# A change to a kernel

A Trainium2 kernel in raw Bass. Each change is traced through the code before it is run; then its result is given, and at the end why.

## The inputs

From the reference program:

~~~python
kernel_name = 'mk_dlrm_tower_d1_rec_r8_39d510'
~~~

The reference program's inputs, by name, type and shape:

~~~text
r_dense_features: float32 [512, 128]
ids: int32 [512, 26]
tbl_0: float32 [1250, 128]
tbl_1: float32 [1000, 128]
tbl_2: float32 [1000, 128]
tbl_3: float32 [125000, 128]
tbl_4: float32 [1250, 128]
tbl_5: float32 [12500, 128]
tbl_6: float32 [1250, 128]
tbl_7: float32 [12500, 128]
tbl_8: float32 [1250, 128]
tbl_9: float32 [1250, 128]
tbl_10: float32 [1250, 128]
tbl_11: float32 [1250, 128]
tbl_12: float32 [1000, 128]
tbl_13: float32 [1000, 128]
tbl_14: float32 [1000, 128]
tbl_15: float32 [12500, 128]
tbl_16: float32 [1250, 128]
tbl_17: float32 [1250, 128]
tbl_18: float32 [1000, 128]
tbl_19: float32 [1000, 128]
tbl_20: float32 [1250, 128]
tbl_21: float32 [12500, 128]
tbl_22: float32 [12500, 128]
tbl_23: float32 [12500, 128]
tbl_24: float32 [1000, 128]
tbl_25: float32 [1000, 128]
W_top1: float32 [607, 512]
b_top1: float32 [512]
W_top2: float32 [512, 256]
b_top2: float32 [256]
W_top3: float32 [256, 1]
~~~

## The kernel

This version passes the check below.

~~~python
from contextlib import ExitStack
import concourse.bass as bass
from concourse import mybir
F32 = mybir.dt.float32
F32R = mybir.dt.float32r
I32 = mybir.dt.int32
U32 = mybir.dt.uint32
ALU = mybir.AluOpType
ACT = mybir.ActivationFunctionType
def bass_dlrm_tower(nc, ids, dense, tables, small_ids, small_tables, w1_pairs, w1_dense, w2, params, out):
    P = 128
    B, D = dense.shape
    NT = len(tables)
    NL = len(small_tables)
    F = NT + NL + 1
    TILES = B // P
    SLOT = 32
    NS = P // SLOT
    NQ = P // NS
    HALF = (F - 1) // 2
    KP = w1_pairs.shape[0]
    NKP = w1_pairs.shape[1]
    H1 = w1_pairs.shape[2]
    H2 = w2.shape[2]
    J1, J2 = H1 // P, H2 // P
    GF = 4
    groups = [list(range(a, min(a + GF, NT))) for a in range(0, NT, GF)]
    NG = len(groups)
    QC = 8
    NCH = NQ // QC
    QB = 4
    KR = 125
    LK = [tbl.shape[0] // KR for tbl in small_tables]
    LKMAX = max(LK)
    RAW, OH = 3, 8
    WARM = 14
    assert LK[0] - 1 <= OH
    assert all(k * KR == tbl.shape[0] for k, tbl in zip(LK, small_tables))
    def onehots_before(i):
        return sum(k - 1 for k in LK[:i])
    with ExitStack() as ctx:
        def sb(name, shape, dt=F32):
            return ctx.enter_context(nc.sbuf_tensor(name, shape, dt))
        def psum(name, shape):
            return ctx.enter_context(nc.psum_tensor(name, shape, F32))
        def sem(name):
            return ctx.enter_context(nc.semaphore(name))
        ids_sb = sb("ids_sb", [P, TILES, NT], I32)
        x_sb = sb("x_sb", [P, TILES, D])
        rows = sb("rows", [P, 2, NT, D])
        small_ids_sb = sb("small_ids_sb", [P, RAW, B], I32)
        table_sb = sb("table_sb", [P, RAW, LKMAX, D])
        table_hi = sb("table_hi", [P, 2, LKMAX, D], F32R)
        table_lo = sb("table_lo", [P, 2, LKMAX, D], F32R)
        onehot = sb("onehot", [P, OH, B], F32R)
        distance = sb("distance", [P, B])
        onehot_act = sb("onehot_act", [P, 2, B], F32R)
        neg_row_no = sb("neg_row_no", [P, len(set(LK)), LKMAX])
        one = sb("one", [P, 1])
        row_no_i = sb("row_no_i", [P, len(set(LK)), LKMAX], I32)
        row_no = sb("row_no", [P, len(set(LK)), LKMAX])
        ident = sb("ident", [P, P])
        featT = sb("featT", [P, TILES, NQ, NS, SLOT])
        xT = sb("xT", [P, TILES, P])
        gram = sb("gram", [P, 2, NQ, F])
        gramT = sb("gramT", [P, 2, F + HALF, SLOT])
        pairs = sb("pairs", [P, 2, F, HALF])
        pairsT = sb("pairsT", [P, 2, NKP, P])
        w1p_sb = sb("w1p_sb", [P, NKP, H1])
        w1d_sb = sb("w1d_sb", [P, 2, H1])
        w1x = sb("w1x", [P, H1])
        w2_sb = sb("w2_sb", [P, J1, H2])
        par_sb = sb("par_sb", [P, J1 + J2 + J2])
        h1T = sb("h1T", [P, 2, J1, P])
        h2T = sb("h2T", [P, 2, J2, P])
        y_sb = sb("y_sb", [1, P, TILES])
        tr_ps = psum("tr_ps", [P, 2, GF, P])
        gram_ps = psum("gram_ps", [P, 2, 2, 512])
        mlp_ps = psum("mlp_ps", [P, 2, 512])
        ids_in, x_in, w1p_in, w1d_in, w2_in, par_in = map(sem, (
            "ids_in", "x_in", "w1p_in", "w1d_in", "w2_in", "par_in"))
        rows_in = [[sem(f"rows_in_{t}_{g}") for g in range(NG)] for t in range(TILES)]
        ident_zero, ident_ready, pad_zero = sem("ident_zero"), sem("ident_ready"), sem("pad_zero")
        w1x_ready = sem("w1x_ready")
        table_in = [sem(f"table_in_{i}") for i in range(NL)]
        small_ids_in = [sem(f"small_ids_in_{i}") for i in range(NL)]
        iota_done, row_no_ready = sem("iota_done"), sem("row_no_ready")
        hi_ready, lo_ready, onehot_made = sem("hi_ready"), sem("lo_ready"), sem("onehot_made")
        one_ready, distance_made, act_onehot_made = sem("one_ready"), sem("distance_made"), sem("act_onehot_made")
        onehot_used, lookup_stored = sem("onehot_used"), sem("lookup_stored")
        tr_done = sem("tr_done")
        tr_stored = sem("tr_stored")
        gram_done = sem("gram_done")
        diag_act, diag_dve = sem("diag_act"), sem("diag_dve")
        gramT_ready, pairs_ready = sem("gramT_ready"), sem("pairs_ready")
        pairsT_done, pairsT_ready = sem("pairsT_done"), sem("pairsT_ready")
        h1_done, h1_ready = sem("h1_done"), sem("h1_ready")
        h2_done, h2_ready = sem("h2_done"), sem("h2_ready")
        y_done, y_ready, y_out = sem("y_done"), sem("y_ready"), sem("y_out")
        LAST = TILES - 1
        def h1_block(t, j):
            if t == LAST:
                return (tr_ps[:, 0, 0, :], tr_ps[:, 1, 0, :], gram_ps[:, 0, 0, 0:P], gram_ps[:, 0, 1, 0:P])[j]
            return mlp_ps[:, j % 2, (j // 2) * P:(j // 2 + 1) * P]
        def pairs_block(t, c):
            if t == LAST:
                return (mlp_ps[0:KP, 1, 0:P], gram_ps[0:KP, 1, 0, 0:P], gram_ps[0:KP, 1, 1, 0:P])[c]
            return mlp_ps[0:KP, 1, c * P:(c + 1) * P]
        def turn(t, g):
            return 1 + t * NG + g
        slot_ends = {LAST - 2: (NG - 2, NG - 2, NG, NG), LAST - 1: (1, NG - 2, NG - 1, NG)}
        def turns_in(t, slot):
            ends = (0,) + slot_ends.get(t, (NG, NG, NG, NG))
            return [g for g in range(ends[slot], ends[slot + 1]) if t < LAST and turn(t + 1, g) > NL]
        block = ctx.enter_context(nc.Block())
        @block.sync
        def _(sp):
            def small_table(i):
                if i >= RAW:
                    sp.wait_ge(lo_ready, i - RAW + 1)
                    sp.wait_ge(onehot_made, onehots_before(i - RAW + 1))
                    sp.wait_ge(act_onehot_made, i - RAW + 1)
                every = bass.AP(small_ids.tensor, small_ids[i:i + 1, :].offset, [[0, P], [1, B]])
                sp.dma_start(small_ids_sb[:, i % RAW, :], every).then_inc(small_ids_in[i], 16)
                src = small_tables[i].rearrange("(p k) d -> p k d", p=KR)
                for part in (slice(0, KR // 16 * 16), slice(KR // 16 * 16, KR)):
                    sp.dma_start(table_sb[part, i % RAW, 0:LK[i], :], src[part]).then_inc(table_in[i], 16)
            sp.dma_start(ids_sb[:, :, :], ids.rearrange("(p t) f -> p t f", t=TILES)).then_inc(ids_in, 16)
            small_table(0)
            small_table(1)
            sp.dma_start(x_sb[:, :, :], dense.rearrange("(p t) d -> p t d", t=TILES)).then_inc(x_in, 16)
            for i in range(2, NL):
                small_table(i)
            sp.dma_start(par_sb[:, :], params).then_inc(par_in, 16)
            sp.dma_start(w1d_sb[:, :, :], w1_dense).then_inc(w1d_in, 16)
            sp.dma_start(w1p_sb[0:KP, :, :], w1_pairs).then_inc(w1p_in, 16)
            sp.dma_start(w2_sb[:, :, :], w2).then_inc(w2_in, 16)
            sp.wait_ge(y_ready, TILES)
            sp.dma_start(out.rearrange("(a p t) o -> a p (t o)", a=1, t=TILES), y_sb[:, :, :]).then_inc(y_out, 16)
            sp.wait_ge(y_out, 16)
        @block.gpsimd
        def _(pool):
            nc.gpsimd.memset(ident[:, :], 0.0).then_inc(ident_zero, 1)
            pool.wait_ge(ident_zero, 1)
            nc.gpsimd.affine_select(out=ident[:, :], in_=ident[:, :], compare_op=ALU.not_equal, fill=1.0,
                                    base=0, pattern=[[-1, P]], channel_multiplier=1).then_inc(ident_ready, 1)
            for m, n in enumerate(sorted(set(LK))):
                last = nc.gpsimd.iota(row_no_i[:, m, :], pattern=[[1, LKMAX]], base=0, channel_multiplier=n)
            last.then_inc(iota_done, 1)
            pool.wait_ge(ids_in, 16)
            for t in range(TILES):
                for g, fs in enumerate(groups):
                    if t >= 2:
                        pool.wait_ge(tr_done, turn(t - 2, g) + 1)
                    for f in fs:
                        pool.indirect_dma_start(
                            out=rows[:, t % 2, f, :], out_offset=None, in_=tables[f][:, :],
                            in_offset=bass.IndirectOffsetOnAxis(ap=ids_sb[:, t, f:f + 1].bitcast(U32), axis=0),
                        ).then_inc(rows_in[t][g], 16)
        def store_features(copy, t, g, n):
            fs = groups[g]
            src = tr_ps[:, n % 2, 0:len(fs), :].rearrange("d f (s q) -> d f s q", s=NS)
            dst = featT[:, t, :, :, 1 + fs[0]:2 + fs[-1]].rearrange("d q s f -> d f s q")
            return copy(dst, src)
        def store_diagonal(copy, t, c, s):
            src = gram_ps[SLOT * s:SLOT * (s + 1), (t * NCH + c) % 2, :, 0:QB * NS * F]
            src = src.rearrange("p b (q r g) -> p b q r g", q=QB, r=NS)[:, :, :, s, :]
            dst = gram[SLOT * s:SLOT * (s + 1), t % 2, c * QC:(c + 1) * QC, :]
            return copy(dst.rearrange("p (b q) g -> p b q g", q=QB), src)
        @block.scalar
        def _(act):
            def features(t, g):
                n = turn(t, g)
                act.wait_ge(tr_done, n + 1)
                store_features(nc.scalar.copy, t, g, n).then_inc(tr_stored, 1)
            def diagonals(t, c):
                act.wait_ge(gram_done, t * NCH + c + 1)
                if c == 0 and t >= 2:
                    act.wait_ge(gramT_ready, 2 * (t - 1))
                for s in (0, 1):
                    last = store_diagonal(nc.scalar.copy, t, c, s)
                last.then_inc(diag_act, 1)
            def hidden1(t):
                if t >= 2:
                    act.wait_ge(h2_done, J2 * (t - 1))
                for j in range(J1):
                    act.wait_ge(h1_done, t * J1 + j + 1)
                    nc.scalar.activation(h1T[:, t % 2, j, :], h1_block(t, j), ACT.Relu,
                                         bias=par_sb[:, j:j + 1]).then_inc(h1_ready, 1)
            def hidden2(t):
                if t >= 2:
                    act.wait_ge(y_done, t - 1)
                for j in range(J2):
                    act.wait_ge(h2_done, t * J2 + j + 1)
                    nc.scalar.activation(h2T[:, t % 2, j, :], mlp_ps[:, j, 0:P], ACT.Relu,
                                         bias=par_sb[:, J1 + j:J1 + j + 1]).then_inc(h2_ready, 1)
            def result(t):
                act.wait_ge(y_done, t + 1)
                nc.scalar.copy(y_sb[0:1, :, t], mlp_ps[0:1, 0, 0:P]).then_inc(y_ready, 1)
            def high_part(i):
                act.wait_ge(table_in[i], 32)
                if i >= 2:
                    act.wait_ge(onehot_used, onehots_before(i - 1))
                half = LK[i] // 2
                for ks in (slice(0, half), slice(half, LK[i])):
                    nc.scalar.copy(table_hi[0:KR, i % 2, ks, :],
                                   table_sb[0:KR, i % RAW, ks, :]).then_inc(hi_ready, 1)
            def last_onehot(i):
                act.wait_ge(small_ids_in[i], 16)
                k, kind = LK[i] - 1, sorted(set(LK)).index(LK[i])
                if i == 0:
                    act.wait_ge(row_no_ready, 2)
                    act.wait_ge(one_ready, 1)
                else:
                    act.wait_ge(act_onehot_made, i)
                nc.scalar.activation(distance[0:KR, :], small_ids_sb[0:KR, i % RAW, :], ACT.Abs,
                                     bias=neg_row_no[0:KR, kind, k:k + 1]).then_inc(distance_made, 1)
                act.wait_ge(distance_made, i + 1)
                nc.scalar.activation(onehot_act[0:KR, i % 2, :], distance[0:KR, :], ACT.Relu, scale=-1.0,
                                     bias=one[0:KR, :]).then_inc(act_onehot_made, 1)
            def store_lookup(i):
                act.wait_ge(onehot_used, onehots_before(i + 1))
                dst = featT[:, :, :, :, 1 + NT + i].rearrange("d t q s -> d t s q")
                src = gram_ps[:, i % 2, 0, :].rearrange("d (t s q) -> d t s q", t=TILES, s=NS)
                nc.scalar.copy(dst, src).then_inc(lookup_stored, 1)
            high_part(0)
            last_onehot(0)
            for i in range(NL):
                if i + 1 < NL:
                    high_part(i + 1)
                    last_onehot(i + 1)
                store_lookup(i)
                if i == 0:
                    act.wait_ge(tr_done, 1)
                    nc.scalar.copy(featT[:, :, :, :, 0].rearrange("d t q s -> d t s q"),
                                   tr_ps[:, 0, :, :].rearrange("d t (s q) -> d t s q", s=NS))
                    nc.scalar.copy(xT[:, :, :], tr_ps[:, 0, :, :]).then_inc(tr_stored, 1)
                if i > 0:
                    features((i - 1) // NG, (i - 1) % NG)
            features((NL - 1) // NG, (NL - 1) % NG)
            for g in range(NG):
                if turn(0, g) > NL:
                    features(0, g)
            act.wait_ge(par_in, 16)
            for t in range(TILES):
                for c in range(NCH - 1):
                    diagonals(t, c)
                if 1 <= t < LAST:
                    hidden1(t - 1)
                for g in turns_in(t, 0):
                    features(t + 1, g)
                diagonals(t, NCH - 1)
                for g in turns_in(t, 1):
                    features(t + 1, g)
                if t >= 1:
                    hidden2(t - 1)
                for g in turns_in(t, 2):
                    features(t + 1, g)
                if t >= 1:
                    result(t - 1)
                for g in turns_in(t, 3):
                    features(t + 1, g)
                if t == LAST - 1:
                    hidden1(t)
            hidden1(LAST)
            hidden2(LAST)
            result(LAST)
        @block.vector
        def _(dve):
            def diagonals(t, c):
                dve.wait_ge(gram_done, t * NCH + c + 1)
                for s in (2, 3):
                    last = store_diagonal(nc.vector.tensor_copy, t, c, s)
                last.then_inc(diag_dve, 1)
            def arrange_pairs(t):
                dve.wait_ge(diag_dve, NCH * (t + 1))
                dve.wait_ge(diag_act, NCH * (t + 1))
                src = gram[:, t % 2, :, :].rearrange("p q g -> p g q")
                nc.vector.transpose(gramT[:, t % 2, 0:F, :], src).then_inc(gramT_ready, 1)
                dve.wait_ge(gramT_ready, 2 * t + 1)
                if t >= 2:
                    dve.wait_ge(pairsT_done, NKP * (t - 1))
                flat = gramT[:, t % 2, :, :].rearrange("p g f -> p (g f)")
                FC = F // NKP
                for c in range(NKP):
                    if c > 0:
                        dve.wait_ge(gramT_ready, 2 * t + 2)
                    diag = bass.AP(flat.tensor, flat.offset + SLOT + c * FC * (SLOT + 1),
                                   [list(flat.ap[0]), [SLOT + 1, FC], [SLOT, HALF]])
                    nc.vector.tensor_copy(pairs[:, t % 2, c * FC:(c + 1) * FC, :], diag).then_inc(pairs_ready, 1)
                    if c == 0:
                        nc.vector.transpose(gramT[:, t % 2, F:F + HALF, :], src[:, 0:HALF, :]).then_inc(gramT_ready, 1)
            def pairs_turned(t):
                if t >= 2:
                    dve.wait_ge(h1_done, J1 * (t - 1))
                for c in range(NKP):
                    dve.wait_ge(pairsT_done, NKP * t + (c + 1 if t == LAST else NKP))
                    nc.vector.tensor_copy(pairsT[0:KP, t % 2, c, :], pairs_block(t, c)).then_inc(pairsT_ready, 1)
            def low_part(i):
                dve.wait_ge(hi_ready, 2 * (i + 1))
                if i >= 2:
                    dve.wait_ge(onehot_used, onehots_before(i - 1))
                nc.vector.tensor_tensor(table_lo[0:KR, i % 2, 0:LK[i], :], table_sb[0:KR, i % RAW, 0:LK[i], :],
                                        table_hi[0:KR, i % 2, 0:LK[i], :].bitcast(F32),
                                        ALU.subtract).then_inc(lo_ready, 1)
            def onehots(i):
                dve.wait_ge(small_ids_in[i], 16)
                kind = sorted(set(LK)).index(LK[i])
                for k in range(LK[i] - 1):
                    n = onehots_before(i) + k
                    if n >= OH:
                        dve.wait_ge(onehot_used, n - OH + 1)
                    nc.vector.tensor_scalar(onehot[0:KR, n % OH, :], small_ids_sb[0:KR, i % RAW, :],
                                            row_no[0:KR, kind, k:k + 1], None,
                                            ALU.is_equal).then_inc(onehot_made, 1)
            nc.vector.memset(one[:, :], 1.0).then_inc(one_ready, 1)
            nc.vector.memset(featT[:, :, :, :, F:SLOT], 0.0).then_inc(pad_zero, 1)
            dve.wait_ge(iota_done, 1)
            nc.vector.tensor_copy(row_no[:, :, :], row_no_i[:, :, :]).then_inc(row_no_ready, 1)
            nc.vector.tensor_scalar(neg_row_no[:, :, :], row_no_i[:, :, :], -1.0, None,
                                    ALU.mult).then_inc(row_no_ready, 1)
            dve.wait_ge(row_no_ready, 1)
            onehots(0)
            low_part(0)
            for i in range(1, NL):
                low_part(i)
                onehots(i)
            dve.wait_ge(w1d_in, 16)
            nc.vector.tensor_tensor(w1x[:, :], w1d_sb[:, 0, :], w1d_sb[:, 1, :], ALU.add).then_inc(w1x_ready, 1)
            for t in range(TILES):
                for c in range(NCH):
                    diagonals(t, c)
                    if 1 <= t < LAST and c == 1:
                        pairs_turned(t - 1)
                arrange_pairs(t)
                if t >= LAST - 1:
                    pairs_turned(t)
        @block.tensor
        def _(pe):
            def turn_features(t, g):
                n = turn(t, g)
                pe.wait_ge(rows_in[t][g], 16 * len(groups[g]))
                if n >= 2:
                    pe.wait_ge(tr_stored, n - 1)
                for i, f in enumerate(groups[g]):
                    last = nc.tensor.transpose(tr_ps[:, n % 2, i, :], rows[:, t % 2, f, :], ident[:, :])
                last.then_inc(tr_done, 1)
            def gram_chunk(t, c):
                m = t * NCH + c
                if m >= 2:
                    pe.wait_ge(diag_act, m - 1)
                    pe.wait_ge(diag_dve, m - 1)
                for i in range(QC):
                    q = c * QC + i
                    four = featT[:, t, q, :, :]
                    dst = gram_ps[:, m % 2, i // QB, (i % QB) * NS * F:(i % QB + 1) * NS * F]
                    last = nc.tensor.matmul(dst.rearrange("p (s f) -> p s f", s=NS),
                                            four.rearrange("d s f -> d (s f)"), four[:, :, 0:F],
                                            start=True, stop=True)
                last.then_inc(gram_done, 1)
            def turn_pairs(t):
                if t >= 1:
                    pe.wait_ge(h2_ready, J2 * t)
                flat = pairs[:, t % 2, :, :].rearrange("p f k -> p (f k)")
                for c in range(NKP):
                    pe.wait_ge(pairs_ready, NKP * t + c + 1)
                    nc.tensor.transpose(pairs_block(t, c), flat[:, c * KP:(c + 1) * KP],
                                        ident[:, :]).then_inc(pairsT_done, 1)
            def layer1_dense(t, j):
                nc.tensor.matmul(h1_block(t, j), w1x[:, j * P:(j + 1) * P], xT[:, t, :], start=True, stop=False)
            def layer1_pairs(t, j, c):
                last = nc.tensor.matmul(h1_block(t, j), w1p_sb[0:KP, c, j * P:(j + 1) * P],
                                        pairsT[0:KP, t % 2, c, :], start=False, stop=(c == NKP - 1))
                if c == NKP - 1:
                    last.then_inc(h1_done, 1)
            def layer1(t):
                pe.wait_ge(pairsT_ready, NKP * (t + 1))
                if t >= 1:
                    pe.wait_ge(y_ready, t)
                for j in range(J1):
                    if j >= 2:
                        pe.wait_ge(h1_ready, t * J1 + j - 1)
                    layer1_dense(t, j)
                    for c in range(NKP):
                        layer1_pairs(t, j, c)
            def layer1_last(t):
                for c in range(NKP):
                    pe.wait_ge(pairsT_ready, NKP * t + c + 1)
                    for j in range(J1):
                        layer1_pairs(t, j, c)
            def layer2_product(t, j, c):
                last = nc.tensor.matmul(mlp_ps[:, j, 0:P], w2_sb[:, c, j * P:(j + 1) * P],
                                        h1T[:, t % 2, c, :], start=(c == 0), stop=(c == J1 - 1))
                if c == J1 - 1:
                    last.then_inc(h2_done, 1)
            def layer2(t):
                for j in range(J2):
                    pe.wait_ge(h1_ready, t * J1 + J1 - 1 + j)
                    for c in range(J1):
                        if j == 0 and c == J1 - 1:
                            pe.wait_ge(h1_ready, (t + 1) * J1)
                        layer2_product(t, j, c)
            def layer2_last(t):
                pe.wait_ge(y_ready, t)
                for c in range(J1):
                    pe.wait_ge(h1_ready, t * J1 + c + 1)
                    for j in range(J2):
                        layer2_product(t, j, c)
            def layer3(t):
                for c in range(J2):
                    pe.wait_ge(h2_ready, t * J2 + c + 1)
                    last = nc.tensor.matmul(mlp_ps[0:1, 0, 0:P], par_sb[:, J1 + J2 + c:J1 + J2 + c + 1],
                                            h2T[:, t % 2, c, :], start=(c == 0), stop=(c == J2 - 1))
                last.then_inc(y_done, 1)
            def lookup(i):
                if i >= 2:
                    pe.wait_ge(lookup_stored, i - 1)
                pe.wait_ge(hi_ready, 2 * i + 1 if i == 0 else 2 * (i + 1))
                bank = gram_ps[:, i % 2, 0, :]
                last_k = LK[i] - 1
                def product(part, k, rows_of_k, start=False, stop=False):
                    return nc.tensor.matmul(bank, part[0:KR, i % 2, k, :], rows_of_k[0:KR], start=start, stop=stop)
                def made_by_dve(k):
                    n = onehots_before(i) + k
                    pe.wait_ge(onehot_made, n + 1)
                    return onehot[:, n % OH, :]
                def made_by_act():
                    pe.wait_ge(act_onehot_made, i + 1)
                    return onehot_act[:, i % 2, :]
                if i == 0:
                    for k in range(last_k):
                        if k == LK[0] // 2:
                            pe.wait_ge(hi_ready, 2)
                        product(table_hi, k, made_by_dve(k), start=(k == 0))
                    product(table_hi, last_k, made_by_act())
                    pe.wait_ge(lo_ready, 1)
                    product(table_lo, last_k, made_by_act())
                else:
                    product(table_hi, last_k, made_by_act(), start=True)
                    pe.wait_ge(lo_ready, i + 1)
                    product(table_lo, last_k, made_by_act())
                for k in range(last_k):
                    if i > 0:
                        product(table_hi, k, made_by_dve(k))
                    product(table_lo, k, made_by_dve(k), stop=(k == last_k - 1)).then_inc(onehot_used, 1)
            pe.wait_ge(ident_ready, 1)
            for i in range(WARM):
                nc.tensor.matmul(gram_ps[:, 1, 1, 0:P], ident[:, :], ident[:, :], start=True, stop=True)
            for i in range(NL):
                lookup(i)
                if i == 0:
                    pe.wait_ge(x_in, 16)
                    for t in range(TILES):
                        last = nc.tensor.transpose(tr_ps[:, 0, t, :], x_sb[:, t, :], ident[:, :])
                    last.then_inc(tr_done, 1)
                if i > 0:
                    turn_features((i - 1) // NG, (i - 1) % NG)
            turn_features((NL - 1) // NG, (NL - 1) % NG)
            for g in range(NG):
                if turn(0, g) > NL:
                    turn_features(0, g)
            pe.wait_ge(pad_zero, 1)
            pe.wait_ge(lookup_stored, NL)
            pe.wait_ge(w1x_ready, 1)
            pe.wait_ge(w1p_in, 16)
            pe.wait_ge(w2_in, 16)
            pe.wait_ge(par_in, 16)
            for t in range(TILES):
                pe.wait_ge(tr_stored, turn(t, NG - 1) + 1)
                gram_chunk(t, 0)
                gram_chunk(t, 1)
                if 1 <= t < LAST:
                    turn_pairs(t - 1)
                for c in range(2, NCH - 1):
                    gram_chunk(t, c)
                if 1 <= t < LAST:
                    layer1(t - 1)
                for g in turns_in(t, 0):
                    turn_features(t + 1, g)
                gram_chunk(t, NCH - 1)
                for g in turns_in(t, 1):
                    turn_features(t + 1, g)
                if t >= 1:
                    layer2(t - 1)
                for g in turns_in(t, 2):
                    turn_features(t + 1, g)
                if t == LAST:
                    pe.wait_ge(diag_act, NCH * TILES - 1)
                    pe.wait_ge(diag_dve, NCH * TILES - 1)
                    for j in range(J1):
                        layer1_dense(LAST, j)
                    turn_pairs(LAST)
                if t >= 1:
                    layer3(t - 1)
                if t == LAST - 1:
                    turn_pairs(t)
                for g in turns_in(t, 3):
                    turn_features(t + 1, g)
                if t == LAST - 1:
                    layer1(t)
            layer1_last(LAST)
            layer2_last(LAST)
            layer3(LAST)
def kernel(**inputs):
    import numpy as np
    import concourse.bacc as bacc
    from concourse.bass_utils import run_bass_kernel_spmd
    P = 128
    NT = 26
    SMALL = 8
    F = NT + 1
    HALF = (F - 1) // 2
    D = inputs["r_dense_features"].shape[1]
    w1 = np.asarray(inputs["W_top1"])
    H1 = w1.shape[1]
    H2 = inputs["W_top2"].shape[1]
    by_size = sorted(range(NT), key=lambda f: inputs[f"tbl_{f}"].shape[0])
    small, large = sorted(by_size[:SMALL]), sorted(by_size[SMALL:])
    slots = [0] + [1 + f for f in large + small]
    place = np.zeros((F, F), np.int64)
    iu, ju = np.triu_indices(F, k=1)
    place[iu, ju] = place[ju, iu] = D + np.arange(len(iu))
    order = np.array([place[slots[f], slots[(f + k) % F]] for f in range(F) for k in range(1, HALF + 1)])
    KP = F * HALF // 3
    w1_pairs = w1[order].reshape(3, KP, H1).transpose(1, 0, 2)
    w1_dense = np.stack([w1[0:D], w1[D + len(iu):]], axis=1)
    w2 = np.asarray(inputs["W_top2"]).reshape(-1, P, H2).transpose(1, 0, 2)
    params = np.concatenate([np.asarray(inputs[k]).reshape(-1, P).T for k in ("b_top1", "b_top2", "W_top3")], axis=1)
    ids = np.asarray(inputs["ids"])
    B = ids.shape[0]
    small_ids = ids[:, small].reshape(P, B // P, SMALL).transpose(2, 1, 0).reshape(SMALL, B)
    data = {"ids": ids[:, large], "small_ids": small_ids, "dense": inputs["r_dense_features"], "w1_pairs": w1_pairs,
            "w1_dense": w1_dense, "w2": w2, "params": params}
    data.update({f"tbl_{i}": inputs[f"tbl_{i}"] for i in range(NT)})
    nc = bacc.Bacc("TRN2", target_bir_lowering=False, num_devices=1)
    arrays, aps = {}, {}
    for name, a in data.items():
        a = np.ascontiguousarray(a)
        arrays[f"in_{name}"] = a
        aps[name] = nc.dram_tensor(f"in_{name}", a.shape, mybir.dt.from_np(a.dtype), kind="ExternalInput").ap()
    out = nc.dram_tensor("out_y", (B, 1), F32, kind="ExternalOutput").ap()
    bass_dlrm_tower(nc, aps["ids"], aps["dense"], [aps[f"tbl_{i}"] for i in large],
                    aps["small_ids"], [aps[f"tbl_{i}"] for i in small], aps["w1_pairs"], aps["w1_dense"], aps["w2"], aps["params"], out)
    r = run_bass_kernel_spmd(nc, [arrays], core_ids=[0])
    return r.results[0]["out_y"]
~~~

## The check

Each version is built for the chip and then run in the instruction-level simulator with its race detector on. The run must end, and the outputs must be finite and agree with the reference within bounds. A version can fail by a data race, a semaphore race, a deadlock, NaN or inf, wrong values, a read of memory that it has not written, or a refusal by the build. The simulator fills memory that was never written with NaN and refuses most reads of bytes that still belong to an earlier tile. The race detector takes semaphore waits and drains, with what follows from them, as order. Queue order serves between TensorE's matmuls and transposes, except in the row-tile case below; on another engine it does not order a compute instruction's write after an earlier compute instruction's read, whatever the distance. It also counts as data races, when nothing orders them, two engines on one PSUM bank and 32-partition quadrant, reads included; two matmuls from different row tiles of one tiling mode into one bank and quadrant; and two Pool instructions in which different Q7 cores both read or both write the same 16 partitions, the cores being counted from each operand's start partition. A wait on an engine's compute instruction covers its earlier compute instructions. Most reads of SBUF or PSUM bytes last written under another tensor's name are refused, padding included.

## Change 1, to the kernel above

~~~diff
--- before.py
+++ after.py
@@ -62,7 +62,6 @@
         ident = sb("ident", [P, P])
         featT = sb("featT", [P, TILES, NQ, NS, SLOT])
         xT = sb("xT", [P, TILES, P])
-        gram = sb("gram", [P, 2, NQ, F])
         gramT = sb("gramT", [P, 2, F + HALF, SLOT])
         pairs = sb("pairs", [P, 2, F, HALF])
         pairsT = sb("pairsT", [P, 2, NKP, P])
@@ -75,7 +74,7 @@
         h2T = sb("h2T", [P, 2, J2, P])
         y_sb = sb("y_sb", [1, P, TILES])
         tr_ps = psum("tr_ps", [P, 2, GF, P])
-        gram_ps = psum("gram_ps", [P, 2, 2, 512])
+        gram_ps = psum("gram_ps", [P, 2, NQ, SLOT])
         mlp_ps = psum("mlp_ps", [P, 2, 512])
         ids_in, x_in, w1p_in, w1d_in, w2_in, par_in = map(sem, (
             "ids_in", "x_in", "w1p_in", "w1d_in", "w2_in", "par_in"))
@@ -91,20 +90,22 @@
         tr_done = sem("tr_done")
         tr_stored = sem("tr_stored")
         gram_done = sem("gram_done")
-        diag_act, diag_dve = sem("diag_act"), sem("diag_dve")
         gramT_ready, pairs_ready = sem("gramT_ready"), sem("pairs_ready")
         pairsT_done, pairsT_ready = sem("pairsT_done"), sem("pairsT_ready")
         h1_done, h1_ready = sem("h1_done"), sem("h1_ready")
         h2_done, h2_ready = sem("h2_done"), sem("h2_ready")
         y_done, y_ready, y_out = sem("y_done"), sem("y_ready"), sem("y_out")
         LAST = TILES - 1
+        def bank(n):
+            half = slice(n % 2 * (NQ // 2), (n % 2 + 1) * (NQ // 2))
+            return gram_ps[:, n // 2, half, :].rearrange("p q f -> p (q f)")
         def h1_block(t, j):
             if t == LAST:
-                return (tr_ps[:, 0, 0, :], tr_ps[:, 1, 0, :], gram_ps[:, 0, 0, 0:P], gram_ps[:, 0, 1, 0:P])[j]
+                return (tr_ps[:, 0, 0, :], tr_ps[:, 1, 0, :], bank(0)[:, 0:P], bank(1)[:, 0:P])[j]
             return mlp_ps[:, j % 2, (j // 2) * P:(j // 2 + 1) * P]
         def pairs_block(t, c):
             if t == LAST:
-                return (mlp_ps[0:KP, 1, 0:P], gram_ps[0:KP, 1, 0, 0:P], gram_ps[0:KP, 1, 1, 0:P])[c]
+                return (mlp_ps[0:KP, 1, 0:P], mlp_ps[0:KP, 1, P:2 * P], mlp_ps[0:KP, 1, 2 * P:3 * P])[c]
             return mlp_ps[0:KP, 1, c * P:(c + 1) * P]
         def turn(t, g):
             return 1 + t * NG + g
@@ -162,24 +163,12 @@
             src = tr_ps[:, n % 2, 0:len(fs), :].rearrange("d f (s q) -> d f s q", s=NS)
             dst = featT[:, t, :, :, 1 + fs[0]:2 + fs[-1]].rearrange("d q s f -> d f s q")
             return copy(dst, src)
-        def store_diagonal(copy, t, c, s):
-            src = gram_ps[SLOT * s:SLOT * (s + 1), (t * NCH + c) % 2, :, 0:QB * NS * F]
-            src = src.rearrange("p b (q r g) -> p b q r g", q=QB, r=NS)[:, :, :, s, :]
-            dst = gram[SLOT * s:SLOT * (s + 1), t % 2, c * QC:(c + 1) * QC, :]
-            return copy(dst.rearrange("p (b q) g -> p b q g", q=QB), src)
         @block.scalar
         def _(act):
             def features(t, g):
                 n = turn(t, g)
                 act.wait_ge(tr_done, n + 1)
                 store_features(nc.scalar.copy, t, g, n).then_inc(tr_stored, 1)
-            def diagonals(t, c):
-                act.wait_ge(gram_done, t * NCH + c + 1)
-                if c == 0 and t >= 2:
-                    act.wait_ge(gramT_ready, 2 * (t - 1))
-                for s in (0, 1):
-                    last = store_diagonal(nc.scalar.copy, t, c, s)
-                last.then_inc(diag_act, 1)
             def hidden1(t):
                 if t >= 2:
                     act.wait_ge(h2_done, J2 * (t - 1))
@@ -221,7 +210,7 @@
             def store_lookup(i):
                 act.wait_ge(onehot_used, onehots_before(i + 1))
                 dst = featT[:, :, :, :, 1 + NT + i].rearrange("d t q s -> d t s q")
-                src = gram_ps[:, i % 2, 0, :].rearrange("d (t s q) -> d t s q", t=TILES, s=NS)
+                src = bank(2 * (i % 2)).rearrange("d (t s q) -> d t s q", t=TILES, s=NS)
                 nc.scalar.copy(dst, src).then_inc(lookup_stored, 1)
             high_part(0)
             last_onehot(0)
@@ -243,13 +232,10 @@
                     features(0, g)
             act.wait_ge(par_in, 16)
             for t in range(TILES):
-                for c in range(NCH - 1):
-                    diagonals(t, c)
                 if 1 <= t < LAST:
                     hidden1(t - 1)
                 for g in turns_in(t, 0):
                     features(t + 1, g)
-                diagonals(t, NCH - 1)
                 for g in turns_in(t, 1):
                     features(t + 1, g)
                 if t >= 1:
@@ -267,16 +253,10 @@
             result(LAST)
         @block.vector
         def _(dve):
-            def diagonals(t, c):
-                dve.wait_ge(gram_done, t * NCH + c + 1)
-                for s in (2, 3):
-                    last = store_diagonal(nc.vector.tensor_copy, t, c, s)
-                last.then_inc(diag_dve, 1)
             def arrange_pairs(t):
-                dve.wait_ge(diag_dve, NCH * (t + 1))
-                dve.wait_ge(diag_act, NCH * (t + 1))
-                src = gram[:, t % 2, :, :].rearrange("p q g -> p g q")
-                nc.vector.transpose(gramT[:, t % 2, 0:F, :], src).then_inc(gramT_ready, 1)
+                dve.wait_ge(gram_done, NCH * (t + 1))
+                src = gram_ps[:, t % 2, :, :].rearrange("p q g -> p g q")
+                nc.vector.transpose(gramT[:, t % 2, 0:F, :], src[:, 0:F, :]).then_inc(gramT_ready, 1)
                 dve.wait_ge(gramT_ready, 2 * t + 1)
                 if t >= 2:
                     dve.wait_ge(pairsT_done, NKP * (t - 1))
@@ -328,10 +308,8 @@
             dve.wait_ge(w1d_in, 16)
             nc.vector.tensor_tensor(w1x[:, :], w1d_sb[:, 0, :], w1d_sb[:, 1, :], ALU.add).then_inc(w1x_ready, 1)
             for t in range(TILES):
-                for c in range(NCH):
-                    diagonals(t, c)
-                    if 1 <= t < LAST and c == 1:
-                        pairs_turned(t - 1)
+                if 1 <= t < LAST:
+                    pairs_turned(t - 1)
                 arrange_pairs(t)
                 if t >= LAST - 1:
                     pairs_turned(t)
@@ -346,17 +324,14 @@
                     last = nc.tensor.transpose(tr_ps[:, n % 2, i, :], rows[:, t % 2, f, :], ident[:, :])
                 last.then_inc(tr_done, 1)
             def gram_chunk(t, c):
-                m = t * NCH + c
-                if m >= 2:
-                    pe.wait_ge(diag_act, m - 1)
-                    pe.wait_ge(diag_dve, m - 1)
+                if t >= 2 and c == 0:
+                    pe.wait_ge(gramT_ready, 2 * (t - 1))
                 for i in range(QC):
                     q = c * QC + i
-                    four = featT[:, t, q, :, :]
-                    dst = gram_ps[:, m % 2, i // QB, (i % QB) * NS * F:(i % QB + 1) * NS * F]
-                    last = nc.tensor.matmul(dst.rearrange("p (s f) -> p s f", s=NS),
-                                            four.rearrange("d s f -> d (s f)"), four[:, :, 0:F],
-                                            start=True, stop=True)
+                    for j in range(NS):
+                        one_sample = featT[:, t, q, j, 0:F]
+                        last = nc.tensor.matmul(gram_ps[SLOT * j:SLOT * j + F, t % 2, q, 0:F], one_sample, one_sample,
+                                                start=True, stop=True)
                 last.then_inc(gram_done, 1)
             def turn_pairs(t):
                 if t >= 1:
@@ -416,10 +391,10 @@
                 if i >= 2:
                     pe.wait_ge(lookup_stored, i - 1)
                 pe.wait_ge(hi_ready, 2 * i + 1 if i == 0 else 2 * (i + 1))
-                bank = gram_ps[:, i % 2, 0, :]
+                out = bank(2 * (i % 2))
                 last_k = LK[i] - 1
                 def product(part, k, rows_of_k, start=False, stop=False):
-                    return nc.tensor.matmul(bank, part[0:KR, i % 2, k, :], rows_of_k[0:KR], start=start, stop=stop)
+                    return nc.tensor.matmul(out, part[0:KR, i % 2, k, :], rows_of_k[0:KR], start=start, stop=stop)
                 def made_by_dve(k):
                     n = onehots_before(i) + k
                     pe.wait_ge(onehot_made, n + 1)
@@ -445,7 +420,7 @@
                     product(table_lo, k, made_by_dve(k), stop=(k == last_k - 1)).then_inc(onehot_used, 1)
             pe.wait_ge(ident_ready, 1)
             for i in range(WARM):
-                nc.tensor.matmul(gram_ps[:, 1, 1, 0:P], ident[:, :], ident[:, :], start=True, stop=True)
+                nc.tensor.matmul(bank(3)[:, 0:P], ident[:, :], ident[:, :], start=True, stop=True)
             for i in range(NL):
                 lookup(i)
                 if i == 0:
@@ -485,8 +460,7 @@
                 for g in turns_in(t, 2):
                     turn_features(t + 1, g)
                 if t == LAST:
-                    pe.wait_ge(diag_act, NCH * TILES - 1)
-                    pe.wait_ge(diag_dve, NCH * TILES - 1)
+                    pe.wait_ge(gramT_ready, 2 * LAST)
                     for j in range(J1):
                         layer1_dense(LAST, j)
                     turn_pairs(LAST)
~~~

### Trace

1. The diff, in order.
- `gram` (SBUF) is dropped.
- `gram_ps` becomes `[P, 2, NQ, SLOT]`.
- Semaphores `diag_act` and `diag_dve` are dropped.
- A helper `bank(n)` is added. `h1_block(LAST, 2..3)` moves to `bank(0)`, `bank(1)`, and `pairs_block(LAST, 1..2)` moves to `mlp_ps[0:KP, 1, P:3P]`.
- `store_diagonal` and both `diagonals` functions go, with their calls on ScalarE and VectorE.
- `store_lookup`, `lookup` and the warm-up matmuls use `bank(...)`.
- `arrange_pairs` transposes directly from `gram_ps`, after `gram_done >= NCH*(t+1)`.
- `pairs_turned(t-1)` moves ahead of `arrange_pairs(t)`.
- `gram_chunk` issues four 27x27 matmuls per `q`, and waits on `gramT_ready`.
- The wait before the last dense layer becomes `gramT_ready >= 2*LAST`.

2. Sizes. NT = 18, NL = 8, F = 27, HALF = 13, KP = 117, NKP = 3, NQ = 32, NS = 4, NCH = 4 and NG = 5. The lookup view `(t s q)` of 512 columns gives TILES = 4, so LAST = 3. `gram_ps` holds 2*32*32*4 = 8192 bytes per partition, which is four banks as before. With two for `tr_ps` and two for `mlp_ps` that makes eight. `bank(n)` is 16*32 = 512 fp32, one whole bank. Half 0 holds banks 0 and 1, and half 1 holds banks 2 and 3. Space and bank boundaries hold.

3. Names. `bank` inside `lookup` became `out`. That assignment is local to `lookup`, so the sync block still stores to the outer `out`. No remaining line names `diag_act`, `diag_dve` or `gram`.

4. Is the new matmul legal? Output is `gram_ps[SLOT*j:SLOT*j+F, t%2, q, 0:F]`, starting at partitions 0, 32, 64 and 96, with K = 128, M = 27 and N = 27. The Trainium skill's tensor engine page takes the column tile from the output's start partition, at those four values. Only column tiles differ, and the PSUM page lets different column tiles use disjoint partitions of one bank. Every group is a single `start=True, stop=True` matmul, so clearing written-bits loses no partial sum. This is legal.

5. Which bytes does it leave unwritten? For each j the written partitions are 32j..32j+26, so 27..31, 59..63, 91..95 and 123..127 are skipped. The removed version used `four` with 4*32 = 128 stationary columns, so all 128 partitions received data, zeros from `pad_zero` in the padding rows.

6. Who reads them? `src = gram_ps[:, t % 2, :, :].rearrange("p q g -> p g q")` followed by `transpose(gramT[:, t % 2, 0:F, :], src[:, 0:F, :])`. The slice cuts columns g to 0..26, but the partition range is still all 128. At t = 0 it reads q = 0..31 on partitions 27..31 and their counterparts.

7. Could an earlier instruction have filled those bytes? Lookups write `bank(0)` for even i and `bank(2)` for odd i, with D = 128 partitions and 512 columns. So q = 0..15 of half 0 holds old lookup data there. The warm-up writes `bank(3)[:, 0:P]`. Bank 1, q = 16..31 of half 0, has no writer before `gram_chunk(0, 2)` and `gram_chunk(0, 3)`, and those write only 27 partitions of each quadrant. `h1_block(LAST, 3)` writes bank 1 only much later. Under the name `gram_ps`, partition 27 at q = 16 is therefore never written when the first transpose runs.
The PSUM page says a matmul sets a quadrant's written-bits for its columns but leaves inactive partitions' data untouched. The contents therefore stay as initialised, NaN in this simulator.

8. Do these values matter numerically? The block transpose puts partition f of each quadrant at column f of `gramT`. The diagonal access uses f = 0..26 and g = f+1..f+13, so columns 27..31 are never selected. The output would not carry the NaN, but the transpose itself reads unwritten memory, which the check forbids. At t = 1, half 1 has the same hole in bank 3, q = 20..31.

9. Waits removed with the diagonals. Reuse of a half: `gram_chunk(2, 0)` waits `gramT_ready >= 2` and `gram_chunk(3, 0)` waits 4. Those values mean both transposes of t-2 are complete. Before t = 0, `lookup_stored >= NL` closes the lookup reads.
Before `layer1_dense(3, j)`, `gramT_ready >= 6` closes all reads of banks 0 and 1, last used at t = 2.

10. Does `gramT` slot 0 suffer a write before old reads finish? At t = 2 `pairs_turned(1)` runs first and waits `pairsT_done >= 6`. TensorE reached 6 only after `pairs_ready >= 6`, covering the copies of t = 0. At t = 3, `pairs_turned(2)` during t = 2 waited 9, covering t = 1. Closed.

11. Deadlock? `pairs_turned(0)` at t = 1 needs `turn_pairs(0)`, which TensorE issues after `gram_chunk(1, 1)`, with no gate on `arrange_pairs(1)`. At t = 2 the gate is `gramT_ready >= 2`, from `arrange_pairs(0)`. At t = 3 the gate is 4, from `arrange_pairs(1)`; the later gate of 6 needs `arrange_pairs(2)`, which follows `turn_pairs(1)`. No cycle.

12. The new `pairs_block(LAST, c)` is three column ranges of the same `mlp_ps` bank. VectorE waits `NKP * t + (c + 1 if t == LAST else NKP)`, so at `pairsT_done` = 10 it may copy block 0. TensorE meanwhile transposes block 1 into that bank, gated only by `pairs_ready >= 11`. Nothing makes that transpose wait for the copy. Partitions 0..116 are shared by both, so bank and quadrants coincide. The old layout used three different banks. The PSUM page counts a TensorE write against a VectorE read there as a collision even at disjoint columns. This is a second real fault, met in the last tile.

13. Weighing. Two faults stand. The transpose of t = 0 touches never-written rows of bank 1 on every schedule and comes early. The unordered bank sharing between `turn_pairs(3)` and `pairs_turned(3)` comes only at the end. The likely first failure is the unwritten read, with the bank race as the alternative should the simulator let those unused NaN rows through.

Verdict before the run: it reads memory that it has not written, or goes out of bounds (chance of passing: 4 in 100).

### Result

The version read memory that it had not written, or went out of bounds.

~~~text
RuntimeError: Attempt to read data for psum tensor gram_ps (id: 2) accessed memory that's partially uninitialized
~~~

## Trying a fix

Steps 5 to 7 found it: the partially uninitialized `gram_ps` is the transpose source whose partitions 27..31 of each quadrant no 27-row matmul writes. All 32 columns of the `featT` slot must be stationary. Step 12's bank sharing in `pairs_block` needs separate banks as well.

~~~diff
--- before.py
+++ after.py
@@ -106,5 +106,5 @@
         def pairs_block(t, c):
             if t == LAST:
-                return (mlp_ps[0:KP, 1, 0:P], mlp_ps[0:KP, 1, P:2 * P], mlp_ps[0:KP, 1, 2 * P:3 * P])[c]
+                return (mlp_ps[0:KP, 1, 0:P], bank(2)[0:KP, 0:P], bank(3)[0:KP, 0:P])[c]
             return mlp_ps[0:KP, 1, c * P:(c + 1) * P]
         def turn(t, g):
@@ -330,6 +330,6 @@
                     q = c * QC + i
                     for j in range(NS):
-                        one_sample = featT[:, t, q, j, 0:F]
-                        last = nc.tensor.matmul(gram_ps[SLOT * j:SLOT * j + F, t % 2, q, 0:F], one_sample, one_sample,
+                        one_sample = featT[:, t, q, j, :]
+                        last = nc.tensor.matmul(gram_ps[SLOT * j:SLOT * (j + 1), t % 2, q, 0:F], one_sample, one_sample[:, 0:F],
                                                 start=True, stop=True)
                 last.then_inc(gram_done, 1)
~~~

The memset of `featT` behind `pad_zero` makes rows 27..31 zeros, so every element the transpose reads is written. Banks 2 and 3 are free by then: `pairs_ready >= 11` follows the wait for `gramT_ready >= 8`, hence both transposes of t = 3. No space is added. The remaining risk is an order that the removed diagonals supplied or a rule on transposes from PSUM; the recount of waits finds none missing. Chance of passing: 87 in 100.

The patched version passed the check.

The run confirms that the patched version passes; it was not run on a chip. The patch cures the fault for the check, giving up the 27-row output; the 27-column moving operand stays. "must be stationary" is too strong: any earlier ordered write of those rows would do. The `pairs_block` hunk was not tested alone; a wait on `pairsT_ready` in `turn_pairs` could also order the blocks.

## Why change 1 failed

The deciding rule is the check's: every byte that a VectorE transpose reads must have been written, even where the value is never used. Before the change the 128 stationary columns filled all partitions, and the diagonals were copied out first.

The rows land in columns 27..31 of `gramT`, while `diag` takes columns 0..26, so by the code this read would not alter a chip's result. The wider operand gives those bytes defined values and changes no output.

On a chip. Only the checker objects to this; by the code and the pages no harm to the result on a chip follows (not run).

The trace in hindsight. The forecast was right. Steps 5 to 7 decided it.
Step 1 is false in a small point: "`pairs_turned(t-1)` moves ahead of `arrange_pairs(t)`". It already stood ahead, inside the loop at `c == 1`; it only left that loop.
The result settles that the simulator refuses the unused rows.
Step 12's second fault showed in no run, but holds by the code: nothing makes block 1 wait for VectorE's copy of block 0 from the same bank and quadrants. Apart from the unwritten read, that collision could harm a chip's result by the PSUM page if the write and the copy overlap in time. The patched version lacks it: `bank(2)[0:KP, 0:P]` and `bank(3)[0:KP, 0:P]` give each block its own bank.

To carry over. When full-width PSUM matmuls are split into narrower ones per quadrant, compare the partitions written with those that the evacuating instruction reads, bank by bank, counting which earlier writers filled the gaps. Where PSUM blocks are moved, check also that a block being written does not share a bank and quadrant with one that another engine copies out, unless a wait orders the two.
